# A change to a kernel

A Trainium2 kernel in Tile. Each change is traced through the code before it is run; then its result is given, and at the end why.

## The inputs

The reference program's inputs, by name, type and shape:

~~~text
x: float32 [6250, 128]
src: int32 [106250]
dst: int32 [106250]
edge_type_6: int32 [106250]
edge_weight: float32 [106250]
node_type_4: int32 [6250]
L0_gnn_Wk: float32 [4, 128, 128]
L0_gnn_Wq: float32 [4, 128, 128]
L0_gnn_Wv: float32 [4, 128, 128]
L0_gnn_Wa: float32 [4, 128, 128]
L0_gnn_rel_pri: float32 [8, 6]
L0_gnn_rel_att: float32 [8, 6, 16, 16]
L0_gnn_rel_msg: float32 [8, 6, 16, 16]
L0_gnn_skip: float32 [4]
L0_gnn_ln_gamma: float32 [128]
L0_gnn_ln_beta: float32 [128]
L1_gnn_W1: float32 [128, 128]
L1_gnn_b1: float32 [128]
L1_gnn_W2: float32 [128, 128]
L1_gnn_b2: float32 [128]
L1_gnn_W3: float32 [128, 128]
L1_gnn_b3: float32 [128]
L1_gnn_g1: float32 [128]
L1_gnn_be1: float32 [128]
L1_gnn_g2: float32 [128]
L1_gnn_be2: float32 [128]
L1_gnn_g3: float32 [128]
L1_gnn_be3: float32 [128]
~~~

## The kernel

This version passes the check below. Parts that the changes do not touch are left out, as marked.

~~~python
from contextlib import ExitStack
import concourse.bass as bass
import concourse.tile as tile
from concourse import mybir
from concourse.bass import ds
from concourse.masks import make_identity
from concourse._compat import with_exitstack
F32 = mybir.dt.float32
I32 = mybir.dt.int32
AF = mybir.ActivationFunctionType
ALU = mybir.AluOpType
AX = mybir.AxisListType
PSUM = bass.MemoryType.PSUM
DRAM = bass.MemoryType.DRAM
P = 128
H, D, R, T = 8, 16, 6, 4
SC = 15
SE = SC * P
HALO = 48
FRONT = 64
BIG = 1e30
NEG = -3.0e38
PADV = 16384.0
EPS = 1e-5
DC = 32
NODE = R * 2 * P + P
STRIDE = (R + 1) * 2 * P
AW = P + DC + 1
def cdiv(a, b):
    return -(-a // b)
class Gnn:
    def __init__(self, ctx, tc, a):
        self.ctx, self.tc, self.nc, self.a = ctx, tc, tc.nc, a
        self.N, self.E = a["x"].shape[0], a["src"].shape[0]
        assert a["x"].shape[1] == P
        self.NT = cdiv(self.N, P)
        self.NB = cdiv(self.N, 4 * P)
        self.NC = cdiv(self.E, P)
        self.CB = cdiv(self.NC, P)
        self.G = cdiv(self.NC, SC)
        self.NA = self.NT * P + P
    def dview(self, ap, off, dims):
        return bass.AP(tensor=ap.tensor, offset=ap.offset + off, ap=dims)
    def tile_rows(self, t):
        return min(P, self.N - t * P)
    def load_rows(self, eng, t, src, shift):
        n = self.E - shift
        full = n // P
        nb, r, rem = full // P, full % P, n % P
        if nb:
            eng.dma_start(t[:, 0:nb, :], self.dview(src, shift, [[P, P], [P * P, nb], [1, P]]))
        if r:
            eng.dma_start(t[0:r, nb, :], self.dview(src, shift + nb * P * P, [[P, r], [1, P]]))
        if rem:
            eng.dma_start(t[r:r + 1, nb, 0:rem], self.dview(src, shift + full * P, [[P, 1], [1, rem]]))
    def edges(self):
        nc, tc, a = self.nc, self.tc, self.a
        E, G, CB, NC = self.E, self.G, self.CB, self.NC
        W = CB * P
        keep = self.keep
        self.idxT = keep.tile([P, W], I32, name="idxT")
        self.srcT = keep.tile([P, W], I32, name="srcT")
        self.relT = keep.tile([P, W], F32, name="relT")
        self.ewT = keep.tile([P, W], F32, name="ewT")
        self.dstp = self.dram.tile([FRONT + W * P + FRONT], F32, name="dstp")
        self.basei = keep.tile([1, G], I32, name="basei")
        self.basepS = keep.tile([P, G], F32, name="basepS")
        self.flag = keep.tile([1, 1], I32, name="flag")
        with tc.tile_pool(name="eg", bufs=1) as sb, tc.tile_pool(name="egp", bufs=2, space=PSUM) as ps:
            def ints(src, shift, pad, nm, eng):
                ti = sb.tile([P, CB, P], I32, name=nm + "i", tag="ti", bufs=2)
                nc.vector.memset(ti, int(pad))
                self.load_rows(eng, ti, src, shift)
                tf = sb.tile([P, CB, P], F32, name=nm + "f")
                nc.vector.tensor_copy(tf, ti)
                return tf
# ... lines 77 to 79 left out
            wf = sb.tile([P, CB, P], F32, name="wf")
            nc.gpsimd.memset(wf, 0.0)
            self.load_rows(nc.scalar, wf, a["edge_weight"], 0)
            dS = sb.tile([P, CB, P], F32, name="dS")
            nc.vector.tensor_scalar(dS, d0, BIG, None, op0=ALU.mult)
            nc.sync.dma_start(self.dview(self.dstp, FRONT, [[P, P], [P * P, CB], [1, P]]), dS)
            fr = sb.tile([2, FRONT], F32, name="fr")
            nc.vector.memset(fr, -1e36)
            nc.sync.dma_start(self.dview(self.dstp, 0, [[FRONT + W * P, 2], [1, FRONT]]), fr)
            bl = sb.tile([1, 2, G], I32, name="bl")
            nc.scalar.dma_start(bl[:, 0, :], self.dview(a["dst"], 0, [[SE, 1], [SE, G]]))
            if G > 1:
                nc.scalar.dma_start(bl[:, 1, 0:G - 1], self.dview(a["dst"], SE - 1, [[SE, 1], [SE, G - 1]]))
            nc.scalar.dma_start(bl[:, 1, G - 1:G], self.dview(a["dst"], E - 1, [[SE, 1], [1, 1]]))
            nc.vector.tensor_copy(self.basei, bl[:, 0, :])
            bf = sb.tile([1, 2, G], F32, name="bf")
            nc.vector.tensor_copy(bf, bl)
            pb = ps.tile([P, G], F32, name="pb", tag="pb")
            nc.tensor.matmul(pb, self.ones[0:1, :], bf[:, 0, :], start=True, stop=True)
            base = sb.tile([P, G], F32, name="base")
            nc.vector.tensor_copy(base, pb)
            nc.vector.tensor_scalar(self.basepS, base, self.iotap, BIG, op0=ALU.add, op1=ALU.mult)
            fi = sb.tile([P, CB, P], F32, name="fi")
            nc.vector.scalar_tensor_tensor(fi, sf, float(R + 1), ef, op0=ALU.mult, op1=ALU.add)
            dT = sb.tile([P, W], F32, name="dT")
            for b in range(CB):
                pt = ps.tile([P, 4, P], F32, name="pt", tag="pt")
                for i, s in enumerate((fi, sf, d0, wf)):
                    nc.tensor.transpose(pt[:, i, :], s[:, b, :], self.ident)
                cs = slice(b * P, b * P + P)
# ... lines 110 to 114 left out
            nc.vector.tensor_tensor(
                self.relT[:, 0:gf * SC].rearrange("p (g c) -> p g c", c=SC),
                dT[:, 0:gf * SC].rearrange("p (g c) -> p g c", c=SC),
                base[:, 0:gf].unsqueeze(2).to_broadcast([P, gf, SC]), op=ALU.subtract)
            if gf * SC < W:
                rest = slice(gf * SC, W)
                nc.vector.tensor_scalar(self.relT[:, rest], dT[:, rest], base[:, G - 1:G], None, op0=ALU.subtract)
            d1 = ints(a["dst"], 1, PADV, "d1", nc.sync)
            dh = ints(a["dst"], HALO, 2 * PADV, "dh", nc.scalar)
            sl = sb.tile([P, 3], F32, name="sl")
            nc.vector.tensor_sub(d1, d1, d0)
            nc.vector.tensor_reduce(sl[:, 0:1], d1, axis=AX.XY, op=ALU.min)
            nc.vector.tensor_sub(dh, dh, d0)
            nc.vector.tensor_reduce(sl[:, 1:2], dh, axis=AX.XY, op=ALU.min)
            nc.vector.tensor_scalar(sl[:, 1:2], sl[:, 1:2], -1.0, None, op0=ALU.add)
            nc.vector.tensor_tensor(sl[:, 2:3], sl[:, 0:1], sl[:, 1:2], op=ALU.min)
            pf = ps.tile([1, P], F32, name="pf", tag="pb")
            nc.tensor.transpose(pf, sl[:, 2:3], self.ident)
            lo = sb.tile([1, 3 * G + P], F32, name="lo")
            nc.vector.tensor_copy(lo[:, 3 * G:], pf)
            nc.vector.tensor_sub(lo[:, 0:G], bf[:, 0, :], bf[:, 1, :])
            nc.vector.tensor_scalar(lo[:, 0:G], lo[:, 0:G], float(P - 1), None, op0=ALU.add)
            lim = sb.tile([1, G], F32, name="lim")
            for g in range(G):
                nc.gpsimd.memset(lim[:, g:g + 1], float(self.low(g)))
            nc.vector.tensor_sub(lo[:, G:2 * G], bf[:, 0, :], lim)
            nc.vector.tensor_scalar(lo[:, 2 * G:3 * G], bf[:, 0, :], -1.0, float(self.N - 1), op0=ALU.mult, op1=ALU.add)
            mn = sb.tile([1, 1], F32, name="mn")
            nc.vector.tensor_reduce(mn, lo, axis=AX.X, op=ALU.min)
            nc.vector.tensor_scalar(mn, mn, 0.0, None, op0=ALU.is_ge)
            nc.vector.tensor_copy(self.flag, mn)
    def low(self, g):
        return max(0, (SE * g * self.N) // self.E - 96)
    def consts(self):
        nc, tc, a = self.nc, self.tc, self.a
        N, NT = self.N, self.NT
        keep = self.keep
        self.ident = keep.tile([P, P], F32, name="ident")
        make_identity(nc, self.ident)
        self.ones = keep.tile([P, P], F32, name="ones")
        nc.vector.memset(self.ones, 1.0)
        ii = keep.tile([P, P], I32, name="ii")
        nc.gpsimd.iota(ii, pattern=[[1, P]], base=0, channel_multiplier=0)
        self.iota = keep.tile([P, P], F32, name="iota")
        nc.vector.tensor_copy(self.iota, ii)
        ip = keep.tile([P, 1], I32, name="ip")
        nc.gpsimd.iota(ip, pattern=[[0, 1]], base=0, channel_multiplier=1)
        self.iotap = keep.tile([P, 1], F32, name="iotap")
        nc.vector.tensor_copy(self.iotap, ip)
        self.Ex = keep.tile([H, P], F32, name="Ex")
        nc.vector.memset(self.Ex, 1.0)
        nc.gpsimd.affine_select(self.Ex, self.Ex, pattern=[[1, P]], compare_op=ALU.is_ge, fill=0.0, base=0, channel_multiplier=-D)
        nc.gpsimd.affine_select(self.Ex, self.Ex, pattern=[[-1, P]], compare_op=ALU.is_ge, fill=0.0, base=D - 1, channel_multiplier=D)
        self.Wa = keep.tile([P, T, P], F32, name="Wa")
        nc.scalar.dma_start(self.Wa, a["L0_gnn_Wa"].rearrange("t i o -> i t o"))
        self.gb = keep.tile([P, 2, P], F32, name="gb")
        nc.scalar.dma_start(self.gb[:, 0, :], a["L0_gnn_ln_gamma"].partition_broadcast(P))
        nc.scalar.dma_start(self.gb[:, 1, :], a["L0_gnn_ln_beta"].partition_broadcast(P))
        self.Wl = keep.tile([P, 3, P], F32, name="Wl")
        self.bn = keep.tile([P, 3, 3], F32, name="bn")
# ... lines 175 to 178 left out
        self.mg = keep.tile([P, NT, T], F32, name="mg")
        self.cx = keep.tile([P, NT], F32, name="cx")
        with tc.tile_pool(name="ct", bufs=1) as sb, tc.tile_pool(name="ctp", bufs=1, space=PSUM) as ps:
            ti = sb.tile([NT, P], I32, name="ti")
            nc.vector.memset(ti, T)
            f = N // P
            if f:
                nc.sync.dma_start(ti[0:f, :], self.dview(a["node_type_4"], 0, [[P, f], [1, P]]))
            if N % P:
                nc.sync.dma_start(ti[f:f + 1, 0:N % P], self.dview(a["node_type_4"], f * P, [[P, 1], [1, N % P]]))
            tf = sb.tile([NT, P], F32, name="tf")
            nc.vector.tensor_copy(tf, ti)
            pt = ps.tile([P, NT], F32, name="pt")
            nc.tensor.transpose(pt, tf, self.ident[0:NT, 0:NT])
            ntp = self.ntp = keep.tile([P, NT], F32, name="ntp")
            nc.vector.tensor_copy(ntp, pt)
            sk = sb.tile([P, T], F32, name="sk")
# ... lines 196 to 199 left out
            for k in range(T):
                nc.vector.tensor_scalar(self.mg[:, :, k], ntp, float(k), sk[:, k:k + 1], op0=ALU.is_equal, op1=ALU.mult)
            nc.vector.tensor_reduce(self.cx, self.mg, axis=AX.X, op=ALU.add)
            nc.vector.tensor_scalar(self.cx, self.cx, -1.0, 2.0, op0=ALU.mult, op1=ALU.add)
    def sort_nodes(self, sb, ps):
        nc = self.nc
        N, NT, NS = self.N, self.NT, self.NS
        M = sb.tile([P, T, NT], F32, name="M")
        for k in range(T):
            nc.vector.tensor_scalar(M[:, k, :], self.ntp, float(k), None, op0=ALU.is_equal)
        Ls = sb.tile([P, P], F32, name="Ls")
        nc.gpsimd.affine_select(Ls, self.ones, pattern=[[1, P]], compare_op=ALU.is_ge, fill=0.0, base=-1, channel_multiplier=-1)
        Mf = M.rearrange("p k t -> p (k t)")
        cnt = ps.tile([P, T * NT], F32, name="cnt", tag="s0")
        nc.tensor.matmul(cnt, self.ones, Mf, start=True, stop=True)
        pre = ps.tile([P, T * NT], F32, name="pre", tag="s1")
        nc.tensor.matmul(pre, Ls, Mf, start=True, stop=True)
        zz = sb.tile([P, T * NT], F32, name="zz")
        nc.vector.memset(zz, 0.0)
        C = sb.tile([P, T * NT], F32, name="C")
        nc.vector.tensor_tensor_scan(C, cnt, zz, 0.0, op0=ALU.add, op1=ALU.add)
        pos = sb.tile([P, T, NT], F32, name="pos")
# ... lines 222 to 224 left out
        A = sb.tile([P, T], F32, name="A")
        Dk = sb.tile([P, T], F32, name="Dk")
        nc.vector.memset(A, 0.0)
        nc.vector.memset(Dk, 0.0)
        ei = sb.tile([P, T], I32, name="ei")
        for k in range(1, T):
            e = C[:, k * NT - 1:k * NT]
            nc.vector.tensor_scalar(ei[:, k:k + 1], e, Dk[:, k - 1:k], float(P - 1), op0=ALU.add, op1=ALU.add)
            nc.vector.tensor_scalar(ei[:, k:k + 1], ei[:, k:k + 1], 7, 7, op0=ALU.arith_shift_right, op1=ALU.logical_shift_left)
            nc.vector.tensor_copy(A[:, k:k + 1], ei[:, k:k + 1])
# ... lines 235 to 237 left out
        pp = sb.tile([P, NT], F32, name="pp")
        nc.vector.tensor_reduce(pp, pos.rearrange("p k t -> p t k"), axis=AX.X, op=ALU.add)
        val = sb.tile([P, NT], F32, name="val")
        nc.vector.tensor_reduce(val, M.rearrange("p k t -> p t k"), axis=AX.X, op=ALU.add)
        pi = sb.tile([P, 3, NT], I32, name="pi")
        nc.vector.tensor_copy(pi[:, 0, :], pp)
        nc.vector.tensor_scalar(pi[:, 1, :], pi[:, 0, :], 7, None, op0=ALU.arith_shift_right)
        nc.vector.tensor_scalar(pi[:, 2, :], pi[:, 0, :], P - 1, None, op0=ALU.bitwise_and)
        hl = sb.tile([P, 2, NT], F32, name="hl")
        nc.vector.tensor_copy(hl, pi[:, 1:3, :])
        nc.vector.scalar_tensor_tensor(hl[:, 0, :], hl[:, 0, :], 1.0, val, op0=ALU.add, op1=ALU.mult)
        nc.vector.tensor_scalar(hl[:, 0, :], hl[:, 0, :], -1.0, None, op0=ALU.add)
        ni = sb.tile([P, NT], I32, name="ni")
        nc.gpsimd.iota(ni, pattern=[[P, NT]], base=0, channel_multiplier=1)
        nf = sb.tile([P, NT], F32, name="nf")
        nc.vector.tensor_copy(nf, ni)
        oh = sb.tile([P, NT, 2, NS], F32, name="oh")
        ol = sb.tile([P, NT, P], F32, name="ol")
        perm = ps.tile([P, 2 * NS], F32, name="perm", tag="s0")
        step = 13
        for t0 in range(0, NT, step):
            n = min(step, NT - t0)
            ts = slice(t0, t0 + n)
            nc.vector.tensor_tensor(oh[:, ts, 1, :], self.iota[:, 0:NS].unsqueeze(1).to_broadcast([P, n, NS]),
                                    hl[:, 0, ts].unsqueeze(2).to_broadcast([P, n, NS]), op=ALU.is_equal)
            nc.vector.tensor_tensor(oh[:, ts, 0, :], oh[:, ts, 1, :], nf[:, ts].unsqueeze(2).to_broadcast([P, n, NS]), op=ALU.mult)
            nc.vector.tensor_tensor(ol[:, ts, :], self.iota.unsqueeze(1).to_broadcast([P, n, P]),
                                    hl[:, 1, ts].unsqueeze(2).to_broadcast([P, n, P]), op=ALU.is_equal)
            for t in range(t0, t0 + n):
                nc.tensor.matmul(perm, ol[:, t, :], oh[:, t].rearrange("p a s -> p (a s)"), start=(t == 0), stop=(t == NT - 1))
        nc.vector.tensor_copy(self.permG, perm[:, 0:NS])
        tr = sb.tile([P, NS], F32, name="tr")
        nc.vector.tensor_scalar(tr, perm[:, NS:2 * NS], -float(self.NA), float(self.NA), op0=ALU.mult, op1=ALU.add)
        nc.vector.tensor_add(tr, tr, perm[:, 0:NS])
        nc.vector.tensor_copy(self.permS, tr)
        nc.vector.tensor_scalar(A, A, 1.0 / P, None, op0=ALU.mult)
        ty = sb.tile([1, NS], F32, name="ty")
        nc.vector.tensor_scalar(ty, self.iota[0:1, 0:NS], A[0:1, 1:2], None, op0=ALU.is_ge)
        for k in range(2, T):
            nc.vector.scalar_tensor_tensor(ty, self.iota[0:1, 0:NS], A[0:1, k:k + 1], ty, op0=ALU.is_ge, op1=ALU.add)
        nc.vector.tensor_scalar(ty, ty, float(NODE), None, op0=ALU.mult)
        nc.vector.tensor_copy(self.wofs, ty)
    def weights(self, sb, ps):
        nc, a = self.nc, self.a
        W3 = []
        for i, nm in enumerate(("Wk", "Wv")):
            w = sb.tile([P, T, P], F32, name="w" + nm)
            nc.sync.dma_start(w, a["L0_gnn_" + nm].rearrange("t i o -> i t o"))
            W3.append(w)
        wc = self.wc.rearrange("p (t c) -> p t c", c=NODE)
        nc.sync.dma_start(wc[:, :, R * 2 * P:], a["L0_gnn_Wq"].rearrange("t i o -> i t o"))
        BD = []
        for i, nm in enumerate(("rel_att", "rel_msg")):
            bd = sb.tile([P, R, P], F32, name="bd" + nm)
            nc.gpsimd.memset(bd, 0.0)
            for h in range(H):
                s = slice(h * D, h * D + D)
                nc.scalar.dma_start(bd[s, :, s], a["L0_gnn_" + nm][h].rearrange("r d o -> d r o"))
            BD.append(bd)
        pr = sb.tile([P, R], F32, name="pr")
        for h in range(H):
            nc.scalar.dma_start(pr[h * D:h * D + D, :], a["L0_gnn_rel_pri"][h].partition_broadcast(D))
        nc.vector.tensor_scalar(pr, pr, D ** -0.5, None, op0=ALU.mult)
        nc.vector.tensor_tensor(BD[0], BD[0], pr.unsqueeze(2).to_broadcast([P, R, P]), op=ALU.mult)
        wT = sb.tile([P, 2, T, P], F32, name="wT")
        for j in range(2):
            pw = ps.tile([P, T, P], F32, name="pw", tag="s1")
            for k in range(T):
                nc.tensor.transpose(pw[:, k, :], W3[j][:, k, :], self.ident)
            nc.scalar.copy(wT[:, j], pw)
        for k in range(T):
            for j in range(2):
                for hf in range(2):
                    pw = ps.tile([P, 3, P], F32, name="pw2", tag="w", bufs=3)
                    nc.tensor.matmul(pw.rearrange("p r f -> p (r f)"), wT[:, j, k, :],
                                     BD[j][:, 3 * hf:3 * hf + 3, :].rearrange("p r f -> p (r f)"), start=True, stop=True)
                    o = wc[:, k, 0:R * 2 * P].rearrange("p (r j f) -> p r j f", j=2, f=P)[:, 3 * hf:3 * hf + 3, j, :]
                    nc.scalar.copy(o, pw)
    def nodes(self):
        nc, tc, a = self.nc, self.tc, self.a
        N, NT, NB = self.N, self.NT, self.NB
        self.NS = NS = (N + T * (P - 1)) // P
        self.node = self.dram.tile([(self.NA + 1) * STRIDE], F32, name="node")
        rows = self.NA + 1
        self.node_rows = self.dview(self.node, 0, [[STRIDE, rows], [1, STRIDE]])
        self.kv = self.dview(self.node, 0, [[2 * P, rows * (R + 1)], [1, 2 * P]])
        self.qt = self.dview(self.node, R * 2 * P, [[STRIDE, rows], [1, P]])
        with tc.tile_pool(name="nw", bufs=1) as wb:
            self.permG = wb.tile([P, NS], I32, name="permG")
            self.permS = wb.tile([P, NS], I32, name="permS")
            self.wofs = wb.tile([1, NS], I32, name="wofs")
            self.wc = wb.tile([P, T * NODE], F32, name="wc")
            with tc.tile_pool(name="ns", bufs=1) as sb, tc.tile_pool(name="nsp", bufs=1, space=PSUM) as ps:
                self.sort_nodes(sb, ps)
                self.weights(sb, ps)
                zq = sb.tile([P, STRIDE], F32, name="zq")
                nc.vector.memset(zq, 0.0)
                n0 = N
                while n0 < rows:
                    n = min(P, rows - n0)
                    nc.sync.dma_start(self.dview(self.node, n0 * STRIDE, [[STRIDE, n], [1, STRIDE]]), zq[0:n, :])
                    n0 += n
            self.edges()
            with tc.tile_pool(name="nd", bufs=3) as sb, tc.tile_pool(name="ndp", bufs=2, space=PSUM) as ps:
                last = None
                rowt = []
                for i in range(6):
                    row = sb.tile([P, STRIDE], F32, name=f"row{i}", tag=f"row{i}", bufs=1)
                    nc.gpsimd.memset(row[:, NODE:], 0.0)
                    rowt.append(row)
                xst, xTt = {}, {}
                def fetch(s):
                    if s < NS:
                        xs = xst[s] = sb.tile([P, P], F32, name="xs", tag="xs", bufs=8)
                        nc.gpsimd.indirect_dma_start(out=xs, out_offset=None, in_=a["x"],
                                                     in_offset=bass.IndirectOffsetOnAxis(ap=self.permG[:, s:s + 1], axis=0))
                def turn(s):
                    if s < NS:
                        px = ps.tile([P, P], F32, name="px", tag="px")
                        nc.tensor.transpose(px, xst.pop(s), self.ident)
                        xT = xTt[s] = sb.tile([P, P], F32, name="xT", tag="xT")
                        nc.vector.tensor_copy(xT, px)
                for s in range(6):
                    fetch(s)
                turn(0)
                for s in range(NS):
                    fetch(s + 6)
                    turn(s + 1)
                    xT = xTt.pop(s)
                    with ExitStack() as es:
                        if last is not None:
                            es.enter_context(tc.issue_after(last.ins))
                        wo = nc.tensor.value_load(self.wofs[0:1, s:s + 1], min_val=0, max_val=(T - 1) * NODE)
                    row = rowt[s % 6]
                    for i in range(4):
                        w = 4 * P if i < 3 else P
                        pr = ps.tile([P, 4 * P], F32, name="prow", tag="prow", bufs=4)
                        last = nc.tensor.matmul(pr[:, 0:w], xT, self.wc[:, ds(wo + i * 4 * P, w)], start=True, stop=True)
                        o = row[:, i * 4 * P:i * 4 * P + w]
                        if i == 1 or (i == 2 and s % 2):
                            nc.vector.tensor_copy(o, pr[:, 0:w])
                        else:
                            nc.scalar.copy(o, pr[:, 0:w])
                    nc.gpsimd.indirect_dma_start(out=self.node_rows, out_offset=bass.IndirectOffsetOnAxis(ap=self.permS[:, s:s + 1], axis=0),
                                                 in_=row, in_offset=None)
    def rsqrt(self, pool, out, v, shape, tag):
        nc = self.nc
        pr = shape[0]
        ti = pool.tile([P] + shape[1:], I32, name=tag + "i", tag=tag + "i")[0:pr]
        t = pool.tile([P] + shape[1:], F32, name=tag + "t", tag=tag + "t")[0:pr]
        nc.vector.tensor_scalar(ti, v.bitcast(I32), 1, None, op0=ALU.logical_shift_right)
        nc.vector.tensor_scalar(out.bitcast(I32), ti, -1.0, float(0x5F3759DF), op0=ALU.mult, op1=ALU.add)
        for c in (3.0, 12.0, 768.0):
            nc.vector.tensor_mul(t, out, out)
            nc.vector.tensor_mul(t, t, v)
            nc.vector.scalar_tensor_tensor(out, t, -c, out, op0=ALU.add, op1=ALU.mult)
        nc.vector.tensor_scalar(out, out, -1.0 / 8192, None, op0=ALU.mult)
    def aggr(self, pool, mv, src, n, tag):
        nc = self.nc
        for i in range(n):
            st = pool.tile([P, 6], F32, name=tag + "st", tag=tag + "st")
            nc.vector.bn_stats(st, src[:, i, :])
            nc.vector.bn_aggr(mv[:, i, :], st)
    def norm(self, pool, out, src, n, tag):
        nc = self.nc
        mv = pool.tile([P, 4, 2], F32, name=tag + "mv", tag=tag + "mv")
        self.aggr(pool, mv, src, n, tag)
        v = pool.tile([P, 4], F32, name=tag + "v", tag=tag + "v")
        r = pool.tile([P, 4], F32, name=tag + "r", tag=tag + "r")
        nc.vector.tensor_scalar(v[:, 0:n], mv[:, 0:n, 1], EPS, None, op0=ALU.add)
        self.rsqrt(pool, r[:, 0:n], v[:, 0:n], [P, 4][0:1] + [n], tag)
        b = pool.tile([P, 4], F32, name=tag + "b", tag=tag + "b")
        nc.vector.scalar_tensor_tensor(b[:, 0:n], mv[:, 0:n, 0], -1.0, r[:, 0:n], op0=ALU.mult, op1=ALU.mult)
        for i in range(n):
            nc.scalar.activation(out[:, i, :], src[:, i, :], AF.Identity, bias=b[:, i:i + 1], scale=r[:, i:i + 1])
    def epilogue(self, b, sb, ps):
        nc, a = self.nc, self.a
        N = self.N
# ... lines 416 to 422 left out
        xr = sb.tile([P, 4, P], F32, name="exr", tag="exr")
# ... lines 424 to 428 left out
        rd = sb.tile([H, 4 * P], F32, name="rd", tag="rd")
        nc.vector.tensor_scalar(rd[:, 0:cols], self.den[0:H, cs], 1e-9, None, op0=ALU.max)
        nc.vector.reciprocal(rd[:, 0:cols], rd[:, 0:cols])
        pe = ps.tile([P, 4 * P], F32, name="pe", tag="ep")
        nc.tensor.matmul(pe[:, 0:cols], self.Ex, rd[:, 0:cols], start=True, stop=True)
        hT = sb.tile([P, 4 * P], F32, name="hT", tag="hT")
        nc.vector.tensor_mul(hT[:, 0:cols], self.agg[:, cs], pe[:, 0:cols])
        dg = self.den[DC:DC + 1, cs]
        dq = sb.tile([P, 4 * P], F32, name="dq", tag="dq")[DC:DC + 1, 0:cols]
        dr = sb.tile([P, 4 * P], F32, name="dr", tag="dr")[DC:DC + 1, 0:cols]
        dp = sb.tile([P, 4 * P], F32, name="dp", tag="dp")[DC:DC + 1, 0:cols]
        di = sb.tile([P, 4 * P], I32, name="di", tag="di")[DC:DC + 1, 0:cols]
        nc.vector.tensor_scalar(dg, dg, 1.0, None, op0=ALU.add)
        nc.vector.tensor_scalar(dq, dg, 1e-30, None, op0=ALU.max)
        nc.vector.tensor_scalar(di, dq.bitcast(I32), 1, None, op0=ALU.logical_shift_right)
        nc.vector.tensor_scalar(dr.bitcast(I32), di, -1.0, float(0x5F3759DF), op0=ALU.mult, op1=ALU.add)
        for _ in range(3):
            nc.vector.tensor_mul(dp, dr, dr)
# ... lines 447 to 450 left out
        pd = ps.tile([P, 4], F32, name="pd", tag="ep")
        for i in range(k):
            nc.tensor.matmul(pd[:, i:i + 1], self.den[DC:DC + 1, n0 + i * P:n0 + i * P + P], self.ones[DC:DC + 1, 0:1], start=True, stop=True)
        dc = sb.tile([P, 4], F32, name="dc", tag="dc")
        nc.vector.tensor_copy(dc[:, 0:k], pd[:, 0:k])
        y = sb.tile([P, 4, P], F32, name="y", tag="y")
        for i, t in enumerate(tl):
            po = ps.tile([P, T, P], F32, name="po", tag="ep")
# ... lines 459 to 462 left out
        z = sb.tile([P, 4, P], F32, name="z", tag="z")
# ... lines 464 to 469 left out
        x1 = sb.tile([P, 4, P], F32, name="x1", tag="x1")
        self.norm(sb, x1, z, k, "n2")
        hs = sb.tile([P, 4, P], F32, name="hs", tag="hs")
# ... lines 473 to 476 left out
        ph = ps.tile([P, 4 * P], F32, name="ph", tag="ep")
        for i in range(k):
            nc.tensor.transpose(ph[:, i * P:i * P + P], hs[:, i, :], self.ident)
        nc.scalar.copy(self.agg[:, cs], ph[:, 0:cols])
    def store_rows(self, eng, dram, n0, t, nn):
        nf = nn // P
        if nf:
            eng.dma_start(dram[n0:n0 + nf * P, :].rearrange("(t p) f -> p t f", p=P), t[:, 0:nf, :])
        if nn % P:
            eng.dma_start(dram[n0 + nf * P:n0 + nn, :], t[0:nn % P, nf, :])
    def base_at(self, eng, g, after):
        with ExitStack() as s:
            if after is not None:
                s.enter_context(self.tc.issue_after(after.ins))
            return eng.value_load(self.basei[0:1, g:g + 1], min_val=0, max_val=self.N - 1)
    def attention_fast(self):
        nc, tc = self.nc, self.tc
        G = self.G
        nc.vector.memset(self.agg, 0.0)
        nc.gpsimd.memset(self.den, 0.0)
        with tc.tile_pool(name="at", bufs=2) as sb, tc.tile_pool(name="ep", bufs=1) as eb, \
                tc.tile_pool(name="atp", bufs=1, space=PSUM) as ps, tc.tile_pool(name="epp", bufs=2, space=PSUM) as eps:
            ub = []
            for i in range(2):
                u = eb.tile([P, AW], F32, name=f"u{i}", tag=f"u{i}")
                nc.vector.memset(u[:, P + H:P + DC], 0.0)
                ub.append(u)
            st = {}
            def load(g):
                nch = min(SC, self.NC - g * SC)
                kv = sb.tile([P, SC, 2 * P], F32, name="kvt", tag="kvt", bufs=3)
                for c in range(nch):
                    col = g * SC + c
                    nc.gpsimd.indirect_dma_start(
                        out=kv[:, c, :], out_offset=None, in_=self.kv,
                        in_offset=bass.IndirectOffsetOnAxis(ap=self.idxT[:, col:col + 1], axis=0))
                bq = self.base_at(nc.sync, g, st.get("dma"))
                qw = sb.tile([P, P], F32, name="qw", tag="qw", bufs=3)
                nc.sync.dma_start(qw, self.qt[ds(bq, P), :])
                dbc = sb.tile([P, SE], F32, name="dbc", tag="dbc")
                ne = nch * P
                nc.scalar.dma_start(dbc[:, 0:ne], self.dstp[FRONT + g * SE:FRONT + g * SE + ne].partition_broadcast(P))
                dh = sb.tile([SC * H, P + 2 * HALO + 2], F32, name="dh", tag="dh", bufs=3)
                st["dma"] = nc.sync.dma_start(dh[0:nch * H, :], self.dview(self.dstp, FRONT + g * SE - HALO - 1, [[P, nch], [0, H], [1, P + 2 * HALO + 2]]))
                st[g] = dict(nch=nch, kv=kv, qw=qw, dbc=dbc, dh=dh)
            def scores(g):
                s = st[g]
                nch, ne = s["nch"], s["nch"] * P
                ST = s["dbc"]
                nc.vector.tensor_scalar(ST[:, 0:ne], s["dbc"][:, 0:ne], self.basepS[:, g:g + 1], None, op0=ALU.is_equal)
                pr = sb.tile([P, SC, P], F32, name="prod", tag="prod", bufs=1)
                for c0 in range(0, nch, 4):
                    k = min(4, nch - c0)
                    pq = ps.tile([P, 4, P], F32, name="pqe", tag="pqe", bufs=2)
# ... lines 531 to 533 left out
                ax = sb.tile([P, SC + 2, H], F32, name="ax", tag="ax", bufs=3)
                nc.vector.tensor_reduce(ax[:, 1:1 + nch, :], pr[:, 0:nch, :].rearrange("p c (h d) -> p c h d", d=D), axis=AX.X, op=ALU.add)
                if g == 0:
                    nc.gpsimd.memset(ax[:, 0, :], 0.0)
                else:
                    pa = st[g - 1]["ax"]
                    nc.scalar.copy(ax[:, 0, :], pa[:, SC, :])
                    nc.scalar.copy(pa[:, SC + 1, :], ax[:, 1, :])
                if g == G - 1:
                    nc.gpsimd.memset(ax[:, nch + 1, :], 0.0)
                s["ax"] = ax
            def gather(g):
                s = st[g]
                nch = s["nch"]
                rows = nch * H
                ax, dh = s["ax"], s["dh"]
                L = P + 2 * HALO
                pa = ps.tile([SC * H, L], F32, name="pa", tag="pa")
                nc.tensor.matmul(pa[0:rows, 0:HALO], ax[:, 0:nch, :].rearrange("p c h -> p (c h)"), self.ident[:, P - HALO:P], start=True, stop=True)
                nc.tensor.transpose(pa[0:rows, HALO:HALO + P], ax[:, 1:nch + 1, :].rearrange("p c h -> p (c h)"), self.ident)
                nc.tensor.matmul(pa[0:rows, HALO + P:L], ax[:, 2:nch + 2, :].rearrange("p c h -> p (c h)"), self.ident[:, 0:HALO], start=True, stop=True)
                dd = sb.tile([SC * H, L + 1], F32, name="dd", tag="dd")
                nc.vector.tensor_sub(dd[0:rows, :], dh[0:rows, 0:L + 1], dh[0:rows, 1:L + 2])
                fw = sb.tile([SC * H, L], F32, name="fw", tag="fw")
                nc.vector.tensor_tensor_scan(fw[0:rows, :], dd[0:rows, 0:L], pa[0:rows, :], NEG, op0=ALU.add, op1=ALU.max)
                bw = sb.tile([SC * H, P + HALO], F32, name="bw", tag="bw")
                nc.vector.tensor_tensor_scan(bw[0:rows, ::-1], dd[0:rows, HALO + 1:L + 1][:, ::-1], fw[0:rows, HALO:L][:, ::-1], NEG, op0=ALU.add, op1=ALU.max)
                pT = sb.tile([SC * H, P], F32, name="pT", tag="pT")
                nc.vector.tensor_sub(pT[0:rows, :], pa[0:rows, HALO:HALO + P], bw[0:rows, 0:P])
                nc.scalar.activation(pT[0:rows, :], pT[0:rows, :], AF.Exp)
                pp = ps.tile([P, SC * H], F32, name="pp", tag="pp")
                nc.tensor.transpose(pp[:, 0:rows], pT[0:rows, :], self.ident[0:rows, 0:rows])
                W = P + H + 1
                PM = sb.tile([P, SC, W], F32, name="PM", tag="PM")
                p3 = pp[:, 0:rows].rearrange("p (c h) -> p c h", h=H)
                nc.scalar.copy(PM[:, 0:nch, P:P + H], p3)
                nc.scalar.copy(PM[:, 0:nch, P + H], self.ewT[:, g * SC:g * SC + nch])
# ... lines 571 to 574 left out
                S = sb.tile([P, SC, P], F32, name="S", tag="S", bufs=1)
                last = nc.vector.tensor_tensor(S[:, 0:nch, :], self.iota.unsqueeze(1).to_broadcast([P, nch, P]),
                                        self.relT[:, g * SC:g * SC + nch].unsqueeze(2).to_broadcast([P, nch, P]), op=ALU.is_equal)
                pu = ps.tile([P, W], F32, name="pu", tag="pu")
# ... lines 579 to 583 left out
                put = ps.tile([P, 2, P], F32, name="put", tag="put")
# ... lines 585 to 601 left out
    def conv_fast(self, tab, sb, ps):
        nc = self.nc
        for g in range(self.G):
            nch = min(SC, self.NC - g * SC)
            hg = sb.tile([P, SC, P], F32, name="hg", tag="hg", bufs=4)
            for c in range(nch):
                col = g * SC + c
                nc.gpsimd.indirect_dma_start(
                    out=hg[:, c, :], out_offset=None, in_=tab,
                    in_offset=bass.IndirectOffsetOnAxis(ap=self.srcT[:, col:col + 1], axis=0))
            S = sb.tile([P, SC, P], F32, name="Sw", tag="Sw")
            for c in range(nch):
                col = g * SC + c
                last = nc.vector.tensor_scalar(S[:, c, :], self.iota, self.relT[:, col:col + 1], self.ewT[:, col:col + 1], op0=ALU.is_equal, op1=ALU.mult)
            pu = ps.tile([P, P], F32, name="pcu", tag="pcu", bufs=2)
            for c in range(nch):
# ... lines 618 to 620 left out
    def conv_layers(self, conv):
        nc, tc, a = self.nc, self.tc, self.a
        N, NB, NT = self.N, self.NB, self.NT
        with tc.tile_pool(name="cv", bufs=2) as sb, tc.tile_pool(name="cvk", bufs=1) as kb, \
                tc.tile_pool(name="cvp", bufs=2, space=PSUM) as ps:
            dinv = kb.tile([P, NT * P], F32, name="dinv")
            for b in range(NB):
                n0, n1 = b * 4 * P, min((b + 1) * 4 * P, NT * P)
                pd = ps.tile([P, 4 * P], F32, name="pdv", tag="pb")
                nc.tensor.matmul(pd[:, 0:n1 - n0], self.ones[DC:DC + 1, :], self.den[DC:DC + 1, n0:n1], start=True, stop=True)
                nc.scalar.copy(dinv[:, n0:n1], pd[:, 0:n1 - n0])
            yT = kb.tile([P, NT * P], F32, name="yT")
            for l in range(3):
                conv(self.tabs[l], sb, ps)
                st = kb.tile([P, NB, 6], F32, name="bst", tag="bst")
                for b in range(NB):
                    n0, n1 = b * 4 * P, min((b + 1) * 4 * P, N)
                    w = n1 - n0
                    z = sb.tile([P, 4 * P], F32, name="cz", tag="cz")
                    nc.vector.tensor_mul(z[:, 0:w], self.agg[:, n0:n1], dinv[:, n0:n1])
                    py = ps.tile([P, 4 * P], F32, name="py", tag="pb")
# ... lines 642 to 644 left out
                mv = sb.tile([P, 2], F32, name="bmv", tag="bmv")
                nc.vector.bn_aggr(mv, st)
                v = sb.tile([P, 1], F32, name="bv", tag="bv")
                r = sb.tile([P, 1], F32, name="br", tag="br")
# ... lines 649 to 651 left out
                sh = sb.tile([P, 1], F32, name="bsh", tag="bsh")
                nc.vector.tensor_mul(sh, mv[:, 0:1], r)
                nc.vector.tensor_sub(sh, self.bn[:, l, 2:3], sh)
                for b in range(NB):
# ... lines 656 to 660 left out
                    ht = sb.tile([P, 4 * P], F32, name="ht", tag="ht", bufs=3)
# ... lines 662 to 666 left out
                    pt = ps.tile([P, 4, P], F32, name="ptt", tag="pt")
# ... lines 668 to 671 left out
                    rows = sb.tile([P, 4, P], F32, name="rows", tag="rows", bufs=3)
                    if l < 2:
                        if nf:
                            nc.scalar.copy(rows[:, 0:nf, :], pt[:, 0:nf, :])
                        if rem:
                            nc.scalar.copy(rows[0:rem, nf, :], pt[0:rem, nf, :])
                        self.store_rows(nc.sync, self.tabs[l + 1], n0, rows, nn)
                    else:
                        x1 = sb.tile([P, 4, P], F32, name="fx1", tag="fx1", bufs=3)
                        if nf:
                            nc.sync.dma_start(x1[:, 0:nf, :], self.x1d[n0:n0 + nf * P, :].rearrange("(t p) f -> p t f", p=P))
                            nc.vector.tensor_add(rows[:, 0:nf, :], x1[:, 0:nf, :], pt[:, 0:nf, :])
                        if rem:
                            nc.vector.memset(rows[:, nf, :], 0.0)
                            nc.sync.dma_start(x1[0:rem, nf, :], self.x1d[n0 + nf * P:n1, :])
                            nc.vector.tensor_add(rows[0:rem, nf, :], x1[0:rem, nf, :], pt[0:rem, nf, :])
                        o = sb.tile([P, 4, P], F32, name="fo", tag="fo", bufs=3)
                        self.norm(sb, o, rows, k, "nf")
                        self.store_rows(nc.sync, a["out"], n0, o, nn)
    def chunk_eq(self, sb, ps, dcol):
        nc = self.nc
        pe = ps.tile([P, P], F32, name="peq", tag="peq")
        nc.tensor.transpose(pe, dcol.to_broadcast([P, P]), self.ident)
        eq = sb.tile([P, P], F32, name="eq", tag="eq")
        nc.vector.tensor_scalar(eq, pe, dcol, None, op0=ALU.is_equal)
        return eq
    def column(self, sb, src, i, dt, nm):
        t = sb.tile([P, 1], dt, name=nm, tag=nm)
        self.nc.vector.tensor_copy(t, src[:, ds(i, 1)])
        return t
    def rows_at(self, sb, tab, idx, w, nm):
        t = sb.tile([P, w], F32, name=nm, tag=nm)
        self.nc.gpsimd.indirect_dma_start(out=t, out_offset=None, in_=tab,
                                          in_offset=bass.IndirectOffsetOnAxis(ap=idx, axis=0))
        return t
    def rows_to(self, tab, idx, t):
        self.nc.gpsimd.indirect_dma_start(out=tab, out_offset=bass.IndirectOffsetOnAxis(ap=idx, axis=0), in_=t, in_offset=None)
    def dst_any(self, sb):
        nc, tc = self.nc, self.tc
        W = self.CB * P
        df = sb.tile([P, W], F32, name="dfT")
        with tc.tile_pool(name="da", bufs=1) as tb, tc.tile_pool(name="dap", bufs=2, space=PSUM) as ps:
            ti = tb.tile([P, self.CB, P], I32, name="dai")
            nc.vector.memset(ti, self.N)
            self.load_rows(nc.sync, ti, self.a["dst"], 0)
            tf = tb.tile([P, self.CB, P], F32, name="daf")
            nc.vector.tensor_copy(tf, ti)
            for b in range(self.CB):
                pt = ps.tile([P, P], F32, name="dpt", tag="dpt")
# ... lines 721 to 723 left out
    def attention_any(self):
        nc, tc = self.nc, self.tc
        NC, NT = self.NC, self.NT
        NR = NT * P + P
        mx = self.dram.tile([NR, H], F32, name="mx")
        av = self.dram.tile([NC * P, H], F32, name="av")
        acc = self.dram.tile([NR, AW], F32, name="acc")
        nc.vector.memset(self.agg, 0.0)
        nc.vector.memset(self.den, 0.0)
        with tc.tile_pool(name="an", bufs=1) as sb, tc.tile_pool(name="anp", bufs=1, space=PSUM) as ps:
            df = self.df
            ini = sb.tile([P, H], F32, name="ini")
            nc.vector.memset(ini, NEG)
            z = sb.tile([P, AW], F32, name="zac")
# ... lines 738 to 741 left out
            with tc.For_i(0, NC, 1) as i:
                ic = self.column(sb, self.idxT, i, I32, "ic")
                dc = self.column(sb, df, i, F32, "dcf")
                di = sb.tile([P, 1], I32, name="dci")
                nc.vector.tensor_copy(di, dc)
                kv = self.rows_at(sb, self.kv, ic, 2 * P, "akv")
                qi = sb.tile([P, 1], I32, name="qci")
                nc.vector.tensor_scalar(qi, dc, float(R + 1), float(R), op0=ALU.mult, op1=ALU.add)
                q = self.rows_at(sb, self.kv, qi, 2 * P, "aq")
                pr = sb.tile([P, P], F32, name="apr")
                nc.vector.tensor_mul(pr, kv[:, 0:P], q[:, 0:P])
                av_t = sb.tile([P, H], F32, name="avt")
                nc.vector.tensor_reduce(av_t, pr.rearrange("p (h d) -> p h d", d=D), axis=AX.X, op=ALU.add)
                nc.sync.dma_start(av[ds(i * P, P), :], av_t)
                eq = self.chunk_eq(sb, ps, dc)
                ng = sb.tile([P, P], F32, name="ang")
                nc.vector.tensor_scalar(ng, eq, -1.0, -NEG, op0=ALU.add, op1=ALU.mult)
                m = sb.tile([P, H], F32, name="am")
                for h in range(H):
                    pa = ps.tile([P, P], F32, name="apa", tag="apa", bufs=2)
                    nc.tensor.transpose(pa, av_t[:, h:h + 1].to_broadcast([P, P]), self.ident)
                    sel = sb.tile([P, P], F32, name="asel", tag="asel", bufs=2)
                    nc.vector.tensor_tensor(sel, pa, eq, op=ALU.mult)
                    nc.vector.tensor_tensor(sel, sel, ng, op=ALU.add)
                    nc.vector.tensor_reduce(m[:, h:h + 1], sel, axis=AX.X, op=ALU.max)
                old = self.rows_at(sb, mx, di, H, "amo")
                nc.vector.tensor_tensor(m, m, old, op=ALU.max)
                self.rows_to(mx, di, m)
            with tc.For_i(0, NC, 1) as i:
                ic = self.column(sb, self.idxT, i, I32, "ic")
                dc = self.column(sb, df, i, F32, "dcf")
                ew = self.column(sb, self.ewT, i, F32, "ewc")
                di = sb.tile([P, 1], I32, name="dci")
                nc.vector.tensor_copy(di, dc)
                kv = self.rows_at(sb, self.kv, ic, 2 * P, "akv")
                av_t = sb.tile([P, H], F32, name="avt")
                nc.sync.dma_start(av_t, av[ds(i * P, P), :])
                m = self.rows_at(sb, mx, di, H, "amo")
                pm = sb.tile([P, AW], F32, name="apm")
# ... lines 781 to 788 left out
                pu = ps.tile([P, AW], F32, name="apu")
# ... lines 790 to 793 left out
            for t in range(NT):
                r = sb.tile([P, AW], F32, name="arow", tag="arow", bufs=2)
                nc.sync.dma_start(r, acc[t * P:t * P + P, :])
                pt = ps.tile([P, 2, P], F32, name="apt", tag="apt", bufs=2)
# ... lines 798 to 801 left out
        with tc.tile_pool(name="ep", bufs=1) as eb, tc.tile_pool(name="epp", bufs=2, space=PSUM) as eps:
            for b in range(self.NB):
                self.epilogue(b, eb, eps)
    def conv_any(self, tab, sb, ps):
        nc, tc = self.nc, self.tc
        NT = self.NT
        acc = self.dram.tile([NT * P + P, P], F32, name="cacc", tag="cacc", bufs=1)
        with tc.tile_pool(name="ca", bufs=1) as tb, tc.tile_pool(name="cap", bufs=1, space=PSUM) as tp:
            df = self.df
            for t in range(NT + 1):
                r = tb.tile([P, P], F32, name="crow", tag="crow", bufs=2)
# ... lines 813 to 818 left out
            with tc.For_i(0, self.NC, 1) as i:
                sc = self.column(tb, self.srcT, i, I32, "csc")
                dc = self.column(tb, df, i, F32, "cdc")
                ew = self.column(tb, self.ewT, i, F32, "cew")
                di = tb.tile([P, 1], I32, name="cdi")
                nc.vector.tensor_copy(di, dc)
                hg = self.rows_at(tb, tab, sc, P, "chg")
                eq = self.chunk_eq(tb, tp, dc)
                nc.vector.tensor_scalar(eq, eq, ew, None, op0=ALU.mult)
                pu = tp.tile([P, P], F32, name="ccu")
# ... lines 829 to 832 left out
            for t in range(NT):
                r = tb.tile([P, P], F32, name="crow", tag="crow", bufs=2)
                nc.sync.dma_start(r, acc[t * P:t * P + P, :])
                pt = tp.tile([P, P], F32, name="cpt", tag="cpt", bufs=2)
                nc.tensor.transpose(pt, r, self.ident)
                nc.vector.tensor_copy(self.agg[:, t * P:t * P + P], pt)
    def build(self):
        ctx, tc, nc = self.ctx, self.tc, self.nc
        self.keep = ctx.enter_context(tc.tile_pool(name="keep", bufs=1))
        self.dram = ctx.enter_context(tc.tile_pool(name="dram", bufs=1, space=DRAM))
        self.agg = self.keep.tile([P, self.NA], F32, name="agg")
        self.den = self.keep.tile([DC + 1, self.NA], F32, name="den")
        self.x1d = self.dram.tile([self.N, P], F32, name="x1d")
        self.tabs = []
        for l in range(3):
            self.tabs.append(self.dram.tile([self.N, P], F32, name=f"tab{l}"))
# ... lines 849 to 854 left out
        with cmp.Else(), tc.tile_pool(name="dk", bufs=1) as dk:
# ... lines 856 to 859 left out
def tile_gnn(ctx: ExitStack, tc: tile.TileContext, a):
    Gnn(ctx, tc, a).build()
_INS = ['x', 'src', 'dst', 'edge_type_6', 'edge_weight', 'node_type_4',
# ... lines 863 to 866 left out
def kernel(**inputs):
# ... lines 868 to 874 left out
    for name in _INS:
        v = _np.ascontiguousarray(inputs[name])
        arrays[f"in_{name}_dram"] = v
        args[name] = nc.dram_tensor(f"in_{name}_dram", v.shape, _mybir.dt.from_np(v.dtype), kind="ExternalInput").ap()
    args["out"] = nc.dram_tensor("out_0_dram", args["x"].shape, F32, kind="ExternalOutput").ap()
# ... lines 880 to 884 left out
~~~

## The check

Each version is built for the chip and then run in the instruction-level simulator with its race detector on. The run must end, and the outputs must be finite and agree with the reference within bounds. A version can fail by a data race, a semaphore race, a deadlock, NaN or inf, wrong values, a read of memory that it has not written, or a refusal by the build. The simulator fills memory that was never written with NaN and refuses most reads of bytes that still belong to an earlier tile. Tile gives a tile its slot at its first write; tiles of one tag take their slots in the order in which the code first writes them, while other ready work may be reordered; a deadlock over slots is found when the kernel is built.

## Change 1, to the kernel above

~~~diff
--- before.py
+++ after.py
@@ -267,7 +267,12 @@
                 nc.tensor.matmul(perm, ol[:, t, :], oh[:, t].rearrange("p a s -> p (a s)"), start=(t == 0), stop=(t == NT - 1))
         nc.vector.tensor_copy(self.permG, perm[:, 0:NS])
         tr = sb.tile([P, NS], F32, name="tr")
-        nc.vector.tensor_scalar(tr, perm[:, NS:2 * NS], -float(self.NA), float(self.NA), op0=ALU.mult, op1=ALU.add)
+        fi = sb.tile([P, NS], I32, name="fi")
+        nc.gpsimd.iota(fi, pattern=[[P, NS]], base=self.NA, channel_multiplier=1)
+        ff = sb.tile([P, NS], F32, name="ff")
+        nc.vector.tensor_copy(ff, fi)
+        nc.vector.tensor_tensor(tr, ff, perm[:, NS:2 * NS], op=ALU.mult)
+        nc.vector.tensor_sub(tr, ff, tr)
         nc.vector.tensor_add(tr, tr, perm[:, 0:NS])
         nc.vector.tensor_copy(self.permS, tr)
         nc.vector.tensor_scalar(A, A, 1.0 / P, None, op0=ALU.mult)
@@ -317,9 +322,9 @@
         nc, tc, a = self.nc, self.tc, self.a
         N, NT, NB = self.N, self.NT, self.NB
         self.NS = NS = (N + T * (P - 1)) // P
-        self.node = self.dram.tile([(self.NA + 1) * STRIDE], F32, name="node")
-        rows = self.NA + 1
-        self.node_rows = self.dview(self.node, 0, [[STRIDE, rows], [1, STRIDE]])
+        rows = self.NA
+        self.node = self.dram.tile([(rows + NS * P) * STRIDE], F32, name="node")
+        self.node_rows = self.dview(self.node, 0, [[STRIDE, rows + NS * P], [1, STRIDE]])
         self.kv = self.dview(self.node, 0, [[2 * P, rows * (R + 1)], [1, 2 * P]])
         self.qt = self.dview(self.node, R * 2 * P, [[STRIDE, rows], [1, P]])
         with tc.tile_pool(name="nw", bufs=1) as wb:
@@ -345,7 +350,7 @@
                     row = sb.tile([P, STRIDE], F32, name=f"row{i}", tag=f"row{i}", bufs=1)
                     nc.gpsimd.memset(row[:, NODE:], 0.0)
                     rowt.append(row)
-                xst, xTt = {}, {}
+                xst, xTt, scs = {}, {}, []
                 def fetch(s):
                     if s < NS:
                         xs = xst[s] = sb.tile([P, P], F32, name="xs", tag="xs", bufs=8)
@@ -378,8 +383,11 @@
                             nc.vector.tensor_copy(o, pr[:, 0:w])
                         else:
                             nc.scalar.copy(o, pr[:, 0:w])
-                    nc.gpsimd.indirect_dma_start(out=self.node_rows, out_offset=bass.IndirectOffsetOnAxis(ap=self.permS[:, s:s + 1], axis=0),
-                                                 in_=row, in_offset=None)
+                    sc = nc.gpsimd.indirect_dma_start(out=self.node_rows, out_offset=bass.IndirectOffsetOnAxis(ap=self.permS[:, s:s + 1], axis=0),
+                                                      in_=row, in_offset=None)
+                    for o in scs:
+                        tc.declare_no_dep(sc.ins, o.ins, reason="each node's row is written once")
+                    scs.append(sc)
     def rsqrt(self, pool, out, v, shape, tag):
         nc = self.nc
         pr = shape[0]
~~~

### Trace

**Step 1. The hunks in order.**
- Hunk 1, `sort_nodes`: new SBUF tiles `fi` (I32) and `ff` (F32), both [P, NS] in pool "ns". Empty slots map to `NA + s*P + p` instead of the single row `NA`. One DVE op on `perm` (PSUM tag "s0") becomes two.
- Hunk 2, `nodes`: `rows` goes from NA+1 to NA. `self.node` grows to NA + NS*P rows and `node_rows` covers all of it. `kv` and `qt` lose row NA, and the zero fill stops at NA.
- Hunk 3: a list `scs`.
- Hunk 4: every row scatter is declared independent of all earlier scatters.

**Step 2. Do the new index tiles hold the right numbers for their lanes?**
`nc.gpsimd.iota(fi, pattern=[[P, NS]], base=self.NA, channel_multiplier=1)` gives NA + 128*s + p at partition p, column s. `perm` comes from `matmul(perm, ol[:, t, :], oh[:, t]...)`. The stationary column is the low 7 bits of the position and the moving column is the high bits, so `perm[p, s]` belongs to position 128*s + p. The layouts agree.

Take N = 1000 as a trial: NT = 8, NA = 1152, NS = (1000+508)//128 = 11. Column 0 starts at 1152 and column 5 at 1792. The last column gives 2432 to 2559, and the tensor has 1152 + 1408 = 2560 rows. The last index is exactly the last legal row.

**Step 3. The arithmetic for full and empty slots.**
`oh[:, ts, 1, :]` is 0 or 1 and `oh[:, ts, 0, :]` is that times the node number. For a full slot, `perm[:, NS:2*NS]` is 1, so `tr = ff*1`, then `ff - tr = 0`, then adding the node number leaves it. For an empty slot, tr = 0, then ff, then ff + 0. The integers are far below 2^24 for an N whose `2*NS` columns fit one bank, so the fp32 conversion of `fi` is exact. The copy into the I32 tile `permS` yields the integer.

**Step 4. Operand legality and writers.**
`iota` on GpSimd writes SBUF, not PSUM. `tensor_tensor(tr, ff, perm[...])` has one SBUF and one PSUM input, within the one-PSUM-input limit that the Trainium skill's PSUM page gives for VectorE. `tensor_sub(tr, ff, tr)` has two SBUF inputs, both from partition 0, and writes elementwise in place.

`fi` is written by `iota`, `ff` by `tensor_copy(ff, fi)`, both before their reads. The other `fi` is in pool "eg", a different pool. No printed line of `sort_nodes`, `weights` or the zero fill uses either name in pool "ns"; lines 222 to 224 and 235 to 237 are left out and decide nothing here. Growth is 8*NS bytes per partition before padding, which is small. `perm` is read before tag "s0" can pass on, as before; no later "s0" tile is printed.

**Step 5. Does anything still read row NA, now outside `kv` and `qt`?**
`qw` reads `self.qt[ds(bq, P), :]` with bq at most N-1, so the highest row is N+126. NA is NT*P + P, at least N + 128, so the access stays inside. For N = 1000 the highest row is 1126, below 1152.

`attention_any` computes `qi = dc*(R+1) + R`. The padding there is `memset(ti, self.N)`, so the largest is 7N + 6, below 7*NA. The gathers through `idxT` use `fi = sf*(R+1) + ef`; the padding values are in the left-out lines 77 to 79. The same src column drives `srcT`, which indexes tables of only N rows in `conv_fast`, so the printed use keeps source values below N. Row NA has no printed reader.

**Step 6. Is every readable row written?**
Rows 0 to N-1 each receive one scatter row. The row tile is full: four copies cover 0 to 511, 512 to 1023, 1024 to 1535 and 1536 to 1663, and `memset(row[:, NODE:], 0.0)` covers 1664 to 1791. The loop `while n0 < rows` fills N to NA-1. With N = 1000 it writes 1000 to 1127 and then 1128 to 1151. Rows from NA up are partly unwritten where the slot is full, but `kv` and `qt` end at NA, so nobody reads them.

**Step 7. Do two undeclared-order scatters ever touch one row?**
Between the scatters, the removed edges matter only if destinations overlap. A node number occurs in exactly one slot: `pos` is a stable sort position. Padding rows NA + 128*s + p are distinct in s and p and lie above every node row. Scatter 0 of the trial uses padding rows 1152 to 1279 at most, scatter 5 uses 1792 to 1919, scatter 10 uses 2432 to 2559. The former shared row NA would have collided; now the sets are disjoint. The skill's DMA page warns that repeated indices within one scatter leave a single writer, and that case is also gone.

**Step 8. Scatters against the zero fill.**
The zero fill writes N to NA-1 from the sync queue. Scatter rows are below N or at least NA. Even if a later scatter lost an indirect edge through an earlier one, the bytes are disjoint. The first scatter's overlap with the fill is not declared away.

**Step 9. Row tile reuse.**
Slots are `rowt[s % 6]`. The copies of s = 6 write row0 while scatter 0 may still read it. That edge is between a copy and a scatter, and `declare_no_dep(sc.ins, o.ins, ...)` names only scatter pairs. Copies for s = 6 wait for scatter 0, those for s = 10 for scatter 4. The reader-writer edges stand. Waiting on semaphores adds no cycle, since edges are only taken away.

**Step 10. Do the later gathers wait for every scatter?**
This is the sharp question. DMA completion is not issue order: the DMA page states that only the full completion count shows the data landed. Formerly the last scatter followed the others by a chain; now a gather in `load` must be ordered after all NS of them. `node_rows` as a scatter target spans the whole tensor, so a history that keeps only the latest full-range writer would give the first gather no wait of its own for scatter NS-2.

The declared statement concerns the pair sc and o, not the gathers, and `self.kv` and `self.qt` still name `self.node`, so their read-after-write relation with each scatter is untouched in the source. Whether the tracker preserves all writers is builder behaviour, and no printed line shows it failing. It remains the principal risk.

**Step 11. The call itself.**
It passes instruction handles of the form `.ins`, as `issue_after(last.ins)` does, with a reason text. At s = 0 the list is empty, at s = 5 five pairs are declared, at s = 10 ten. The reused name `o` is reassigned before its next use as a destination. Nothing here changes an operand.

**Step 12. Weighing.**
Values, bounds and coverage agree on every trial trip, and the removed edges join writes of disjoint rows. The riskiest new access is the unchained scatter to `self.node_rows`. Between scatters it is closed by `base=self.NA` with `pattern=[[P, NS]]`, which makes padding rows distinct. Toward the gathers it rests on the reads of the same `self.node`. The forecast is a pass, with a data race between a scatter and a later gather as the next likeliest result.

Verdict before the run: it passes the check (chance of passing: 70 in 100).

### Result

The version passed the check.

## Why change 1 passed

A near version failed with a data race:

~~~text
RaceCondition: Single-core race (core 0)
WRITE(node_135) without proper synchronization with prior op WRITE(node_135) that updates DMASW6_49 to 208, but this WRITE only waited on DMASW6_49 >= 192. Both are SDMA packets (numbered per (queue, engine) ring, over the whole run, in the order their producers registered them): prior is packets on SWDGE queue 0 (qPoolDynamic) engines 0,1,2,3,4,5,6,7,8,9,10,11,12,13,14,15 (#102 on engine 0); current is packets on SWDGE queue 0 (qPoolDynamic) engines 0,1,2,3,4,5,6,7,8,9,10,11,12,13,14,15 (#103 on engine 0): the two DMAs spray these bytes over their engines differently (or the simulator does no [cut]
[cut]
~~~

From that version to this one:

~~~diff
--- before.py
+++ after.py
@@ -268,5 +268,10 @@
         nc.vector.tensor_copy(self.permG, perm[:, 0:NS])
         tr = sb.tile([P, NS], F32, name="tr")
-        nc.vector.tensor_scalar(tr, perm[:, NS:2 * NS], -float(self.NA), float(self.NA), op0=ALU.mult, op1=ALU.add)
+        fi = sb.tile([P, NS], I32, name="fi")
+        nc.gpsimd.iota(fi, pattern=[[P, NS]], base=self.NA, channel_multiplier=1)
+        ff = sb.tile([P, NS], F32, name="ff")
+        nc.vector.tensor_copy(ff, fi)
+        nc.vector.tensor_tensor(tr, ff, perm[:, NS:2 * NS], op=ALU.mult)
+        nc.vector.tensor_sub(tr, ff, tr)
         nc.vector.tensor_add(tr, tr, perm[:, 0:NS])
         nc.vector.tensor_copy(self.permS, tr)
@@ -318,7 +323,7 @@
         N, NT, NB = self.N, self.NT, self.NB
         self.NS = NS = (N + T * (P - 1)) // P
-        self.node = self.dram.tile([(self.NA + 1) * STRIDE], F32, name="node")
-        rows = self.NA + 1
-        self.node_rows = self.dview(self.node, 0, [[STRIDE, rows], [1, STRIDE]])
+        rows = self.NA
+        self.node = self.dram.tile([(rows + NS * P) * STRIDE], F32, name="node")
+        self.node_rows = self.dview(self.node, 0, [[STRIDE, rows + NS * P], [1, STRIDE]])
         self.kv = self.dview(self.node, 0, [[2 * P, rows * (R + 1)], [1, 2 * P]])
         self.qt = self.dview(self.node, R * 2 * P, [[STRIDE, rows], [1, P]])
~~~

The riskiest lines are `for o in scs:` with `tc.declare_no_dep(sc.ins, o.ins, ...)`. They remove the direct edges between all row scatters, so no two scatters that nothing else orders may write the same row. Every node number sits in one slot. The danger is the empty slots.

The passing kernel sent every empty slot to row `self.NA`, and there the scatters were still ordered. The near version kept that mapping together with the same declarations. Its run reports WRITE(node_135) against a prior WRITE(node_135). Both are on SWDGE queue 0: the prior one updates DMASW6_49 to 208, while the current one waited only for 192. The message does not name the instructions; they are likely two row scatters that both hold empty slots.

In this version `nc.gpsimd.iota(fi, pattern=[[P, NS]], base=self.NA, channel_multiplier=1)` gives slot (p, s) the row NA + 128s + p. `tr = ff - ff * perm` keeps it only for empty slots, and adding the node number restores full ones. `rows + NS * P` makes the last such row legal. `rows = self.NA` keeps these unevenly written rows out of `kv` and `qt`.

The deciding rule comes from the message together with the DMA skill page: one queue does not order the writes of two DMAs, so unordered scatters need disjoint destinations.

The trace in hindsight. The forecast was right. Step 7 decided it: padding rows are distinct in s and p, and the shared row NA "would have collided", as the near run shows. Step 1 is false in "One DVE op on `perm` becomes two": the old op gives way to three Vector instructions, `tensor_copy`, `tensor_tensor` and `tensor_sub`, and only the second reads `perm`. The other numbers recount correctly for the trial N = 1000. Step 5 rested partly on the left-out padding of `sf` and `ef`, step 7 on the left-out lines that form `pos`. The pass settles step 10's doubt for the checked run: the later reads of `self.node` were ordered after the unchained scatters. It does not settle the chip.

To carry over. When a change declares indirect scatters independent, list every destination index, the ones for empty slots included. Check that no two scatters share a row, that the last row is in bounds, and that readers exclude the padding rows.
